# A change to a kernel

A Trainium2 kernel in raw Bass for eight cores. Each change is traced through the code before it is run; then its result is given, and at the end why.

## The inputs

From the reference program:

~~~python
kernel_name = 'mk_xattn_ffn_d1_seqx_r2_94c7ef'
~~~

The reference program's inputs, by name, type and shape, before any split over the cores:

~~~text
x: float32 [16, 224, 512]
ctx_1024: float32 [16, 750, 512]
mask_BxS2_ik0: int32 [16, 750]
L0_xattn_Wq: float32 [512, 512]
L0_xattn_bq: float32 [512]
L0_xattn_Wk: float32 [512, 512]
L0_xattn_bk: float32 [512]
L0_xattn_Wv: float32 [512, 512]
L0_xattn_bv: float32 [512]
L0_xattn_Wo: float32 [512, 512]
L0_xattn_bo: float32 [512]
L0_ffn_w_gate: float32 [2048, 512]
L0_ffn_w_up: float32 [2048, 512]
L0_ffn_w_down: float32 [512, 2048]
~~~

## The kernel

This version passes the check below. Parts that the changes do not touch are left out, as marked.

~~~python
from contextlib import ExitStack, contextmanager
import concourse.bass as bass
from concourse import mybir
ALU = mybir.AluOpType
ACT = mybir.ActivationFunctionType
AX = mybir.AxisListType
F32 = mybir.dt.float32
F32R = mybir.dt.float32r
BF16 = mybir.dt.bfloat16
I16 = mybir.dt.int16
I32 = mybir.dt.int32
CORES = 8
P = 128
BATCH, SQ, SK, H = 16, 224, 750, 512
B = BATCH // CORES
NH, HD = 16, 32
INNER = 2048
KC, IC = H // P, INNER // P
TOK = B * SQ
QT = SQ // 2
TILES = TOK // QT
WIN = 192
CH = WIN // 2
KEYS = B * WIN
STARTS = [SK - WIN, SK - 2 * WIN, SK - 3 * WIN, 0]
OVERLAP = 4 * WIN - SK
NWIN = len(STARTS)
PRODUCTS = ((0, 0), (0, 1), (1, 0))
QUADS = NH // 4
UNITS = B * QUADS
PARTS = 3
SCALE = HD ** -0.5
MASKED = -(2.0 ** 100)
MAGIC = 12582912.0
EPS = 1e-5
NBLK = INNER // 512
FREE = INNER * H // P
CHUNKS = 4
CF = FREE // CHUNKS
FFN_WEIGHTS = ("gate", "up", "down")
HALF = INNER // 2
def at_least(eng, sem, value):
    if value > 0:
        eng.wait_ge(sem, value)
def rows_of(j):
    return slice(j * HD, (j + 1) * HD)
@contextmanager
def cleared_semaphores(nc, tag):
    taken = []
    def sem(name):
        taken.append(nc.alloc_semaphore(name=tag + name))
        return taken[-1]
    yield sem
    nc.all_engine_barrier()
    nc.clear_and_free_semaphores(taken)
    nc.all_engine_barrier()
class Ternary:
    def __init__(self, nc, c, d, ctx):
        sem = lambda n: ctx.enter_context(nc.semaphore("t_" + n))
        self.nc, self.c, self.d = nc, c, d
        self.loaded = [[sem(f"loaded{m}_{k}") for k in range(CHUNKS)] for m in range(3)]
        self.summed, self.totalled, self.mean_chain = sem("summed"), sem("totalled"), sem("mean_chain")
        self.inverted, self.rounded = sem("inverted"), sem("rounded")
        self.scaled = [sem(f"scaled{k}") for k in range(CHUNKS)]
        self.done = [[sem(f"done{m}_{k}") for k in range(CHUNKS)] for m in range(3)]
    def raw(self, m, k):
        return self.c["raw"][m % 2][:, k * CF:(k + 1) * CF]
    def load(self, sp, m, k):
        if m == 2:
            sp.wait_ge(self.done[0][k], 1)
        sp.dma_start(self.raw(m, k), self.d[FFN_WEIGHTS[m]][:, k * CF:(k + 1) * CF]).then_inc(self.loaded[m][k], 16)
    def magnitude(self, act, m, k, junk):
        at_least(act, self.summed, CHUNKS * m + k)
        act.wait_ge(self.loaded[m][k], 16)
        self.nc.scalar.activation(junk, self.raw(m, k), ACT.Abs,
                                  accum_out=self.c["part"][:, m, k:k + 1]).then_inc(self.summed, 1)
    def total_of(self, m):
        return self.c["bank"][6][:, 480 + CHUNKS * m:480 + CHUNKS * (m + 1)]
    def total(self, pe, m):
        pe.wait_ge(self.summed, CHUNKS * (m + 1))
        self.nc.tensor.matmul(self.total_of(m), self.c["ones"][:], self.c["part"][:, m, :], start=True, stop=True,
                              skip_group_check=True).then_inc(self.totalled, 1)
    def mean(self, dve, m):
        c, nc = self.c, self.nc
        dve.wait_ge(self.totalled, m + 1)
        nc.vector.tensor_reduce(c["wsum"][:, m:m + 1], self.total_of(m), AX.X, ALU.add).then_inc(self.mean_chain, 1)
        dve.wait_ge(self.mean_chain, 2 * m + 1)
        nc.vector.tensor_scalar(c["wmean"][:, m:m + 1], c["wsum"][:, m:m + 1], 1.0 / (INNER * H), 1e-5,
                                ALU.mult, ALU.max).then_inc(self.mean_chain, 1)
        dve.wait_ge(self.mean_chain, 2 * m + 2)
        nc.vector.reciprocal(c["winv"][:, m:m + 1], c["wmean"][:, m:m + 1]).then_inc(self.inverted, 1)
    def integers(self, act, m, k):
        act.wait_ge(self.inverted, m + 1)
        self.nc.scalar.activation(self.chunk(m, k).bitcast(I16), self.raw(m, k), ACT.Copy,
                                  scale=self.c["winv"][:, m:m + 1]).then_inc(self.scaled[k], 1)
    def signs(self, dve, m, k):
        dve.wait_ge(self.scaled[k], 1)
        t = self.chunk(m, k)
        self.nc.vector.tensor_scalar(t, t.bitcast(I16), -1.0, 1.0, ALU.max, ALU.min).then_inc(self.done[m][k], 1)
    def ternary(self, dve, m, k):
        t, nth = self.chunk(m, k), CHUNKS * m + k + 1
        dve.wait_ge(self.inverted, m + 1)
        self.nc.vector.tensor_scalar(t.bitcast(I16), self.raw(m, k), self.c["winv"][:, m:m + 1], 1.0,
                                     ALU.mult, ALU.min).then_inc(self.rounded, 1)
        dve.wait_ge(self.rounded, nth)
        self.nc.vector.tensor_scalar(t, t.bitcast(I16), -1.0, None, ALU.max).then_inc(self.done[m][k], 1)
    def ready(self, pe, m):
        for k in range(CHUNKS):
            pe.wait_ge(self.done[m][k], 1)
    def chunk(self, m, k):
        return self.flat(m)[:, k * CF:(k + 1) * CF]
    def flat(self, m):
        return self.c[FFN_WEIGHTS[m]].rearrange("p a n -> p (a n)")
class Ffn:
    CA, CB = 7, 8
    def __init__(self, nc, c, d, tern, ctx, tile):
        sem = lambda n: ctx.enter_context(nc.semaphore("m_" + n))
        self.nc, self.c, self.d, self.tern, self.att = nc, c, d, tern, None
        room = c["raw"][1][0:QT]
        take = lambda at, n: room[:, at:at + n]
        self.h = take(0, INNER)
        self.sl = [take(INNER + i * 512, 512) for i in range(2)]
        self.hq = [take(INNER + 1024 + i * INNER // 2, INNER // 2).bitcast(BF16) for i in range(2)]
        self.y = [take(2 * INNER + 1024 + i * H, H) for i in range(2)]
        at = 2 * INNER + 1024 + 2 * H
        self.hi = take(at + IC * QT // 2, INNER // 2).bitcast(I16)
        self.hqT = c["raw"][1][:, at:at + IC * QT // 2].bitcast(BF16).rearrange("p (k t) -> p k t", t=QT)
        spare = c["late_x"]
        self.xn = spare[0:QT, 0:H]
# ... lines 130 to 138 left out
        self.hmax, self.hclip, self.hs = tile("hmax", [QT, NBLK + 1], F32), tile("hclip", [QT, 1], F32), tile("hs", [QT, 2], F32)
        bank = c["bank"]
        self.pT, self.pX, self.pG, self.pU, self.pD = bank[6], bank[7], bank[0:2], bank[2:4], bank[5]
        self.pH, self.pH0, self.pH1 = (bank[i].bitcast(BF16).rearrange("p (k t) -> p k t", t=P) for i in (4, 6, 7))
        self.turned_x = self.pT.bitcast(BF16)[:, 0:KC * QT].rearrange("p (c t) -> p c t", c=KC)
        self.a_ready = sem("a_ready")
# ... lines 145 to 154 left out
    def store(self, sp):
        for t in range(TILES - 1):
            sp.wait_ge(self.y_ready, t + 1)
            sp.dma_start(self.d["out"][t * QT:(t + 1) * QT, :], self.y[t % 2]).then_inc(self.y_stored[t % 2], 16)
        self.store_last(sp, 0)
    def all_stored(self, sp):
        sp.wait_ge(self.y_stored[0], 16 * TILES // 2)
        sp.wait_ge(self.y_stored[1], 16 * (TILES // 2 + 1))
    def store_last(self, eng, g):
        eng.wait_ge(self.y_ready, TILES + g)
        at = slice(g * H // 2, (g + 1) * H // 2)
        eng.dma_start(self.d["out"][(TILES - 1) * QT:TILES * QT, at], self.y[(TILES - 1) % 2][:, at]).then_inc(self.y_stored[1], 16)
    def biased(self, pool, t):
        pool.wait_ge(self.c["bo_loaded"], 16)
        pool.wait_ge(self.c["normed"], TILES)
        self.nc.gpsimd.tensor_tensor(self.x1[t], self.x1[t], self.c["bo"][0:QT, :], ALU.add).then_inc(self.x_biased, 1)
    def power(self, pool, t):
        pool.wait_ge(self.veps_ready, t + 1)
        pool.wait_ge(self.x_biased, TILES)
        self.nc.gpsimd.tensor_tensor(self.rstd[:], self.veps[:], self.c["half"][0:QT, 0:1], ALU.pow).then_inc(self.rstd_ready, 1)
    def project(self, pe, t):
        pe.wait_ge(self.c["wo_loaded"], 16)
        if self.att:
            pe.wait_ge(self.att["o_taken"], QUADS if t < 2 else UNITS)
        at_least(pe, self.x1_ready, t)
        for k in range(KC):
            ins = self.nc.tensor.matmul(self.pX[0:QT, :], self.c["oT"][:, k, t * QT:(t + 1) * QT], self.c["wo"][:, k, :],
                                        start=(k == 0), stop=(k == KC - 1))
        ins.then_inc(self.a_ready, 1)
    def turn_x(self, pe, t):
        pe.wait_ge(self.xq_ready, t + 1)
        at_least(pe, self.xq_placed, t)
        pe.wait_ge(self.tern.mean_chain, 5)
        for k in range(KC):
            ins = self.nc.tensor.transpose(self.turned_x[:, k, :], self.xq[t % 2][:, k * P:(k + 1) * P], self.c["ident_bf"][0:QT, 0:QT])
        ins.then_inc(self.xq_turned, 1)
    def gate_up(self, pe, t, n):
        if n == 0:
            pe.wait_ge(self.xq_placed, t + 1)
        if t == 0 and n == 0:
            self.tern.ready(pe, 1)
            if self.att:
                pe.wait_ge(self.att["p_ready"], 2 * UNITS)
        at_least(pe, self.h_ready, NBLK * t + n - 1)
        for pout, w in ((self.pG, self.c["gate"]), (self.pU, self.c["up"])):
            for k in range(KC):
                ins = self.nc.tensor.matmul(pout[n % 2][0:QT, :], self.xqT[t % 2][:, k, :], w[:, k, n * 512:(n + 1) * 512],
                                       start=(k == 0), stop=(k == KC - 1))
        ins.then_inc(self.gu_ready, 1)
    def hidden_bank(self, t, g):
        return (self.pH, self.pH0)[g if t == TILES - 1 else 0]
    def turn_h(self, pe, t, g):
        pe.wait_ge(self.hq_ready, 2 * t + g + 1)
        if g == 0 or t == TILES - 1:
# ... lines 209 to 212 left out
            if self.att:
                pe.wait_ge(self.att["o_taken"], UNITS)
        else:
            pe.wait_ge(self.h_placed, 2 * t + 1)
        for k in range(8):
            at = (8 * g + k) * P
            out = self.pH1 if (t, g) == (TILES - 1, 0) and k >= 4 else self.hidden_bank(t, g)
            ins = self.nc.tensor.transpose(out[:, k, 0:QT], self.hq[t % 2][:, at:at + P], self.c["ident_bf"][0:QT, 0:QT])
        ins.then_inc(self.h_turned, 1)
    def down(self, pe, t):
        if t == 0:
            self.tern.ready(pe, 2)
        pe.wait_ge(self.h_placed, 2 * t + 2)
        at_least(pe, self.y_ready, t)
        for k in range(IC):
            ins = self.nc.tensor.matmul(self.pD[0:QT, :], self.hqT[:, k, :], self.c["down"][:, k, :], start=(k == 0), stop=(k == IC - 1))
        ins.then_inc(self.d_ready, 1)
    def down_last(self, pe):
# ... lines 231 to 233 left out
        for part in range(2):
            pe.wait_ge(self.h_placed, 2 * t + part + 1)
            pe.wait_ge(self.h_rest_placed, 1)
            for g, out in enumerate((self.pD, self.pG[0])):
                for k in range(part * IC // 2, (part + 1) * IC // 2):
                    ins = self.nc.tensor.matmul(out[0:QT, 0:H // 2], self.hqT[:, k, :], self.c["down"][:, k, g * H // 2:(g + 1) * H // 2],
                                                start=(k == 0), stop=(k == IC - 1))
                if part == 1:
                    ins.then_inc(self.d_ready, 1)
    def place_x(self, act, t):
        act.wait_ge(self.xq_turned, t + 1)
        at_least(act, self.gu_ready, NBLK * (t - 1))
        self.nc.scalar.activation(self.xqT[t % 2], self.turned_x, ACT.Copy).then_inc(self.xq_placed, 1)
    def silu(self, act, t, n):
        act.wait_ge(self.gu_ready, NBLK * t + n + 1)
        at_least(act, self.h_ready, NBLK * t + n - 1)
        self.nc.scalar.activation(self.sl[n % 2], self.pG[n % 2][0:QT, :], ACT.Silu, scale=self.gu[t][:, 0:1]).then_inc(self.sl_ready, 1)
    def place_h(self, act, t, g):
        act.wait_ge(self.h_turned, 2 * t + g + 1)
        if g == 0:
            at_least(act, self.d_ready, t)
        self.nc.scalar.activation(self.hqT[:, 8 * g:8 * g + 8, :], self.hidden_bank(t, g)[:, :, 0:QT], ACT.Copy).then_inc(self.h_placed, 1)
    def place_first(self, act):
        act.wait_ge(self.h_turned, 2 * TILES - 1)
        act.wait_ge(self.d_ready, TILES - 1)
        self.nc.scalar.activation(self.hqT[:, 0:4, :], self.pH[:, 0:4, 0:QT], ACT.Copy).then_inc(self.h_placed, 1)
    def place_second(self, dve):
        dve.wait_ge(self.h_turned, 2 * TILES - 1)
        dve.wait_ge(self.d_ready, TILES - 1)
        self.nc.vector.tensor_copy(self.hqT[:, 4:8, :], self.pH1[:, 4:8, 0:QT]).then_inc(self.h_rest_placed, 1)
    def scale_h(self, act, t, g):
        act.wait_ge(self.chain_b, self.CB * t + self.CB)
        self.nc.scalar.activation(self.hi[:, g * HALF:(g + 1) * HALF], self.h[:, g * HALF:(g + 1) * HALF], ACT.Copy,
                                  scale=self.hs[:, 1:2]).then_inc(self.h_scaled[g], 1)
    def residual(self, dve, t):
        dve.wait_ge(self.a_ready, t + 1)
        dve.wait_ge(self.x_biased, t + 1)
        self.nc.vector.tensor_tensor(self.x1[t], self.pX[0:QT, :], self.x1[t], ALU.add).then_inc(self.x1_ready, 1)
    def moments(self, dve, t):
        dve.wait_ge(self.x1_ready, t + 1)
        self.nc.vector.bn_stats(self.stats[:], self.x1[t])
        self.nc.vector.drain()
        self.nc.vector.bn_aggr(self.mv[:], self.stats[:]).then_inc(self.chain_a, 1)
        dve.wait_ge(self.chain_a, self.CA * t + 1)
        self.nc.vector.tensor_scalar(self.veps[:], self.mv[:, 1:2], EPS, None, ALU.add).then_inc(self.veps_ready, 1)
    def scaled(self, dve, t):
        dve.wait_ge(self.rstd_ready, t + 1)
        self.nc.vector.tensor_scalar(self.xn, self.x1[t], self.mv[:, 0:1], self.rstd[:], ALU.subtract, ALU.mult).then_inc(self.chain_a, 1)
        dve.wait_ge(self.chain_a, self.CA * t + 2)
        self.nc.vector.tensor_reduce(self.amax[:], self.xn, AX.X, ALU.max, apply_absolute_value=True).then_inc(self.chain_a, 1)
# ... lines 284 to 297 left out
    def gated(self, dve, t, n):
        if n in (0, 2):
            at_least(dve, self.hq_ready, 2 * t - 1 + n // 2 if t else 0)
        dve.wait_ge(self.sl_ready, NBLK * t + n + 1)
        self.nc.vector.tensor_tensor(self.h[:, n * 512:(n + 1) * 512], self.sl[n % 2], self.pU[n % 2][0:QT, :], ALU.mult).then_inc(self.h_ready, 1)
    def largest(self, dve, t, n):
        dve.wait_ge(self.h_ready, NBLK * t + n + 1)
        self.nc.vector.tensor_reduce(self.hmax[:, n:n + 1], self.h[:, n * 512:(n + 1) * 512], AX.X, ALU.max,
                                apply_absolute_value=True).then_inc(self.chain_b, 1)
# ... lines 307 to 318 left out
    def quantised_h(self, dve, t, g):
        dve.wait_ge(self.h_scaled[g], t + 1)
        at_least(dve, self.h_turned, 2 * (t - 2) + g + 1)
        at = slice(g * HALF, (g + 1) * HALF)
        self.nc.vector.tensor_scalar(self.hq[t % 2][:, at], self.hi[:, at], 127.0, None, ALU.min).then_inc(self.hq_ready, 1)
    def result(self, dve, t):
        dve.wait_ge(self.d_ready, t + 1)
        dve.wait_ge(self.dq_ready, t + 1)
        at_least(dve, self.y_stored[t % 2], 16 * (t // 2))
        self.nc.vector.scalar_tensor_tensor(out=self.y[t % 2], in0=self.pD[0:QT, :], scalar=self.dq[t][:], in1=self.x1[t],
                                       op0=ALU.mult, op1=ALU.add).then_inc(self.y_ready, 1)
    def result_last(self, dve, g):
        t = TILES - 1
        dve.wait_ge(self.d_ready, TILES + g)
        dve.wait_ge(self.dq_ready, TILES)
        dve.wait_ge(self.y_stored[1], 16 * (TILES // 2 - 1))
        at = slice(g * H // 2, (g + 1) * H // 2)
        out = (self.pD, self.pG[0])[g]
        self.nc.vector.scalar_tensor_tensor(out=self.y[t % 2][:, at], in0=out[0:QT, 0:H // 2], scalar=self.dq[t][:], in1=self.x1[t][:, at],
                                            op0=ALU.mult, op1=ALU.add).then_inc(self.y_ready, 1)
    def pool_early(self, pool, n):
        if n == 0:
            for t in range(TILES):
                self.biased(pool, t)
        if n == 4:
            self.power(pool, 0)
        if n == 5:
            self.power(pool, 1)
    def scale_last(self, dve):
        dve.wait_ge(self.chain_b, self.CB * TILES)
        self.nc.vector.tensor_scalar(self.hi[:, HALF:], self.h[:, HALF:], self.hs[:, 1:2], 127.0, ALU.mult, ALU.min).then_inc(self.h_scaled[1], 1)
    def pool_main(self, pool):
        self.power(pool, 2)
        self.power(pool, 3)
    def pe_early(self, pe, n):
        if n == 4:
            self.project(pe, 0)
        if n == 5:
            self.project(pe, 1)
            self.tern.total(pe, 2)
        if n == 6:
            self.turn_x(pe, 0)
# ... lines 361 to 382 left out
    def act_early(self, act, n):
        if n == 7:
            self.place_x(act, 0)
            self.nc.scalar.activation(self.unused[:], self.c["half"][0:QT, 0:1], ACT.Silu)
# ... lines 387 to 413 left out
    def dve_early(self, dve, n):
        if n == 4:
            self.residual(dve, 0)
            self.moments(dve, 0)
        if n == 5:
            self.scaled(dve, 0)
            self.quantised(dve, 0)
            self.tern.mean(dve, 2)
            self.residual(dve, 1)
        if n == 6:
            self.moments(dve, 1)
            self.scaled(dve, 1)
    def dve_main(self, dve):
        for t in range(TILES):
            self.gated(dve, t, 0)
            if t == 0:
                self.quantised(dve, 1)
            else:
                self.quantised_h(dve, t - 1, 1)
            self.gated(dve, t, 1)
            self.largest(dve, t, 0)
            self.largest(dve, t, 1)
            if t == 1:
                self.tern.signs(dve, 2, 3)
            if t in (1, 2):
                self.quantised(dve, t + 1)
            if t > 1:
                self.result(dve, t - 2)
            self.gated(dve, t, 2)
            self.largest(dve, t, 2)
            if t == 0:
                self.tern.signs(dve, 2, 0)
            if t < 2:
                self.residual(dve, t + 2)
                self.moments(dve, t + 2)
            self.gated(dve, t, 3)
            self.largest(dve, t, 3)
            self.hidden_scale(dve, t)
            if t < 2:
                self.scaled(dve, t + 2)
            if t == TILES - 1:
                self.scale_last(dve)
            self.quantised_h(dve, t, 0)
            if t == 0:
                self.tern.signs(dve, 2, 1)
                self.tern.signs(dve, 2, 2)
        self.quantised_h(dve, TILES - 1, 1)
        self.place_second(dve)
        self.result(dve, TILES - 2)
        for g in range(2):
            self.result_last(dve, g)
class Attention:
    def __init__(self, nc, c, d, ctx):
        sem = lambda n: ctx.enter_context(nc.semaphore("a_" + n))
        self.nc, self.c, self.d = nc, c, d
        bank = c["bank"]
        self.pK, self.pX, self.pQ, self.pV = bank[0:4], bank[4:8], bank[4:8], bank[4:8]
        self.pM = bank[7][0:CH, 508:508 + 2 * B]
        self.pS, self.pE = c["banks"][0:QT, 0:4, 0:2 * WIN], c["banks"][0:CH, 0:4, :]
        self.pN = bank[6].bitcast(BF16)[:, 0:B * SQ]
        self.pO = bank[4:6]
        self.x_loaded = [sem(f"x_loaded{b}") for b in range(B)]
        self.ctx_loaded = [sem(f"ctx_loaded{k}") for k in range(KC)]
        self.row_loaded, self.counted, self.flagged, self.constant = sem("row_loaded"), sem("counted"), sem("flagged"), sem("constant")
        self.wq_loaded, self.wv_loaded, self.mask_loaded = sem("wq_loaded"), sem("wv_loaded"), sem("mask_loaded")
        self.bias_loaded, self.bv_loaded = sem("bias_loaded"), sem("bv_loaded")
        self.stat_done, self.veps_ready, self.rstd_ready = sem("stat_done"), sem("veps_ready"), sem("rstd_ready")
        self.ident_bf_done, self.picked, self.turned, self.placed = sem("ident_bf_done"), sem("picked"), sem("turned"), sem("placed")
        self.q_ready, self.q_taken = sem("q_ready"), sem("q_taken")
        self.wq_high, self.wq_low, self.xT_low = sem("wq_high"), sem("wq_low"), sem("xT_low")
        self.wv_high, self.wv_low = sem("wv_high"), sem("wv_low")
        self.general = None
    def window(self, sem):
        self.mask_ready, self.col_ready, self.col_taken = sem("mask_ready"), sem("col_ready"), sem("col_taken")
        self.ctx_high, self.ctx_low = sem("ctx_high"), sem("ctx_low")
        self.k_ready, self.k_taken, self.v_ready, self.v_taken = sem("k_ready"), sem("k_taken"), sem("v_ready"), sem("v_taken")
        self.s_ready, self.max_done = sem("s_ready"), sem("max_done")
        self.parted, self.nm_turned, self.nm_placed = sem("parted"), sem("nm_turned"), sem("nm_placed")
        self.e_ready, self.p_ready, self.o_ready = sem("e_ready"), sem("p_ready"), sem("o_ready")
        self.inverted, self.o_taken = sem("inverted"), sem("o_taken")
    def first_loads(self, sp):
        c, d = self.c, self.d
        sp.dma_start(c["mask_row"], d["mask"].rearrange("b k -> (b k)").rearrange("(a n) -> a n", a=1)).then_inc(self.row_loaded, 16)
        self.load_keys(sp, 0)
        for b in range(B):
            self.load_x(sp, b)
        self.load_keys(sp, 1)
    def load_keys(self, sp, k):
        c, d = self.c, self.d
        sp.dma_start(c["kc"][:, k, :], d["kc"][k]).then_inc(self.ctx_loaded[k], 16)
    def load_x(self, sp, b):
        c, d = self.c, self.d
        at = slice(2 * b * H, 2 * (b + 1) * H)
        sp.dma_start(c["x"][:, at], d["x"][:, at]).then_inc(self.x_loaded[b], 16)
    def load_mask(self, sp, w, loaded):
        sp.wait_ge(self.constant, 7)
        for b in range(B):
            sp.dma_start(self.c["mask_i"][0:P:HD, b, :], self.d["mask"][b:b + 1, STARTS[w]:STARTS[w] + WIN].to_broadcast([P // HD, WIN])).then_inc(loaded, 16)
    def next_loads(self, sp):
        c, d = self.c, self.d
        self.load_keys(sp, 2)
        self.load_keys(sp, 3)
        sp.dma_start(c["wq"], d["wq"].rearrange("p (c n) -> p c n", c=KC)).then_inc(self.wq_loaded, 16)
        sp.dma_start(c["bias"][:], d["bias"]).then_inc(self.bias_loaded, 16)
        self.load_mask(sp, 0, self.mask_loaded)
        sp.dma_start(c["bv"][:], d["bv"].to_broadcast([CH, H])).then_inc(self.bv_loaded, 16)
        sp.dma_start(c["wv"], d["wv"].rearrange("p (c n) -> p c n", c=KC)).then_inc(self.wv_loaded, 16)
    def load_bo(self, sp):
        sp.dma_start(self.c["bo"][0:QT, :], self.d["bo"].to_broadcast([QT, H])).then_inc(self.c["bo_loaded"], 16)
    def late_loads(self, sp):
        c, d = self.c, self.d
        sp.dma_start(c["wo"][:], d["wo"].rearrange("p (c n) -> p c n", c=KC)).then_inc(c["wo_loaded"], 16)
    def pool_constants(self, pool):
# ... lines 527 to 534 left out
        nc.gpsimd.memset(c["mask_i"][:], 0).then_inc(self.constant, 1)
        nc.gpsimd.memset(c["mxs"][:], 0.0).then_inc(self.constant, 1)
    def pool_power(self, pool):
        pool.wait_ge(self.constant, 7)
        pool.wait_ge(self.veps_ready, 1)
        self.nc.gpsimd.tensor_tensor(self.c["rstd"][:], self.c["veps"][:], self.c["half"][0:QT, 0:TILES], ALU.pow).then_inc(self.rstd_ready, 1)
    def count(self, act):
        act.wait_ge(self.row_loaded, 16)
        self.nc.scalar.activation(self.c["scrap_row"], self.c["mask_row"].rearrange("a (b k) -> a b k", b=B)[:, :, 0:STARTS[0]], ACT.Abs,
                                  accum_out=self.c["early"][:]).then_inc(self.counted, 1)
    def flag(self, dve):
        dve.wait_ge(self.counted, 1)
        self.nc.vector.tensor_scalar(self.c["flag"][:], self.c["early"][:], 0.0, None, ALU.not_equal).then_inc(self.flagged, 1)
        dve.wait_ge(self.flagged, 1)
    def norm(self, dve):
# ... lines 550 to 559 left out
        dve.wait_ge(self.constant, 7)
        nc.vector.tensor_copy(c["ident_bf"][:], c["ident"][:]).then_inc(self.ident_bf_done, 1)
        nc.vector.tensor_reduce(c["pick4"][:], c["ident"][:].rearrange("p (j r) -> p r j", r=HD)[:, 0:PARTS * QUADS, :], AX.X, ALU.add
                                ).then_inc(self.picked, 1)
        dve.wait_ge(self.picked, 1)
        nc.vector.tensor_reduce(c["pick1"][:], c["pick4"][:].rearrange("p (t q) -> p q t", t=PARTS), AX.X, ALU.add).then_inc(self.picked, 1)
        dve.wait_ge(self.picked, 2)
        nc.vector.tensor_copy(c["pick"][:], c["pick1"][:].rearrange("p (q a) -> p q a", a=1).to_broadcast([P, QUADS, CH])).then_inc(self.picked, 1)
        dve.wait_ge(self.rstd_ready, 1)
        for j in range(TILES):
            nc.vector.tensor_scalar(c["xhat"][:, j * H:(j + 1) * H], c["x"][:, j * H:(j + 1) * H], c["mv"][:, j, 0:1], c["rstd"][:, j:j + 1],
                                    ALU.subtract, ALU.mult).then_inc(c["normed"], 1)
    def mask_rows(self, dve, loaded, w):
        nc, c = self.nc, self.c
        dve.wait_ge(loaded, 16 * B)
        nc.vector.tensor_scalar(c["mbias"][:], c["mask_i"][:].rearrange("p b (a k) -> p b a k", a=1).to_broadcast([P, B, 2, WIN]),
                                0.0, MASKED, ALU.is_equal, ALU.mult).then_inc(self.mask_ready, 1)
        if w == NWIN - 1:
            dve.wait_ge(self.mask_ready, 1)
            nc.vector.memset(c["mbias"][:, :, :, WIN - OVERLAP:WIN], MASKED).then_inc(self.mask_ready, 1)
    def mask_columns(self, dve):
        dve.wait_ge(self.col_ready, 1)
        self.nc.vector.tensor_copy(self.c["mcol"][:], self.pM).then_inc(self.col_taken, 1)
    def keys(self, dve, m):
        dve.wait_ge(self.k_ready, m + 1)
        dve.wait_ge(self.bias_loaded, 16)
        self.nc.vector.tensor_scalar(self.c["kT"][:, m, :], self.pK[m][:, 0:KEYS], self.c["bias"][:, KC + m:KC + m + 1], None,
                                     ALU.add).then_inc(self.k_taken, 1)
    def values(self, dve, j):
        dve.wait_ge(self.v_ready, j + 1)
        dve.wait_ge(self.bv_loaded, 16)
        self.nc.vector.tensor_tensor(self.c["v"][:, j, :], self.pV[j][0:CH, :], self.c["bv"][:], ALU.add).then_inc(self.v_taken, 1)
    def largest(self, dve, i, b, g, mx):
        dve.wait_ge(self.s_ready, i + 1)
        out = mx[:, b, :, 4 * g:4 * g + 4].rearrange("q a j -> q j a")
        self.nc.vector.tensor_reduce(out, self.pS.rearrange("q j (a k) -> q j a k", a=2), AX.X, ALU.max, negate=True).then_inc(self.max_done, 1)
    def parts(self, dve, b, done):
        nc, c = self.nc, self.c
        at_least(dve, self.max_done, done)
        of = c["mx"][:, b].rearrange("q a (g j) -> q a j g", j=4)
        rest = c["mx_rest"][:, b].rearrange("q a (g j) -> q a j g", j=4)
        to = [c["mxs"][:, b].rearrange("q a (j r) -> q a j r", r=HD)[:, :, :, t * QUADS:(t + 1) * QUADS] for t in range(PARTS)]
        nc.vector.tensor_copy(to[0], of).then_inc(self.parted, 1)
        dve.wait_ge(self.parted, 4 * b + 1)
        nc.vector.tensor_tensor(rest, of, to[0], ALU.subtract).then_inc(self.parted, 1)
        nc.vector.tensor_tensor(to[1], of, to[0], ALU.subtract).then_inc(self.parted, 1)
        dve.wait_ge(self.parted, 4 * b + 3)
        nc.vector.tensor_tensor(to[2], rest, to[1], ALU.subtract).then_inc(self.parted, 1)
    def place_maxima(self, dve):
        dve.wait_ge(self.nm_turned, B)
        self.nc.vector.tensor_copy(self.c["nmT"][:].rearrange("p b t -> p (b t)"), self.pN).then_inc(self.nm_placed, 1)
    def normalise(self, dve, n):
        nc, c = self.nc, self.c
        b, g = place(n)
        dve.wait_ge(self.o_ready, n + 1)
        nc.vector.reciprocal(c["rs"][:, n % 2, :], self.pO[n % 2][:, SQ:2 * SQ]).then_inc(self.inverted, 1)
        dve.wait_ge(self.inverted, n + 1)
        nc.vector.tensor_tensor(c["oT"][:, g, b * SQ:(b + 1) * SQ], self.pO[n % 2][:, 0:SQ], c["rs"][:, n % 2, :], ALU.mult).then_inc(self.o_taken, 1)
    def place_x(self, act, j):
        act.wait_ge(self.turned, j + 1)
        self.nc.scalar.activation(self.c["xT_parts"][0][:, :, j * QT:(j + 1) * QT], self.pX[j][:, 0:KC * QT].rearrange("p (c t) -> p c t", c=KC),
                                  ACT.Copy).then_inc(self.placed, 1)
    def wq_to_high(self, act):
        act.wait_ge(self.wq_loaded, 16)
        for half in range(2):
            of = slice(half * KC // 2, (half + 1) * KC // 2)
            self.nc.scalar.activation(self.c["wq_parts"][0][:, of], self.c["wq"][:, of], ACT.Copy).then_inc(self.wq_high, 1)
    def wq_to_low(self, dve, half):
        dve.wait_ge(self.wq_high, half + 1)
        of = slice(half * KC // 2, (half + 1) * KC // 2)
        self.nc.vector.tensor_tensor(self.c["wq_parts"][1][:, of], self.c["wq"][:, of], self.c["wq_parts"][0][:, of].bitcast(F32),
                                     ALU.subtract).then_inc(self.wq_low, 1)
    def wv_to_high(self, act):
        act.wait_ge(self.wv_loaded, 16)
        self.nc.scalar.activation(self.c["wv_parts"][0], self.c["wv"], ACT.Copy).then_inc(self.wv_high, 1)
    def wv_to_low(self, dve):
        dve.wait_ge(self.wv_high, 1)
        self.nc.vector.tensor_tensor(self.c["wv_parts"][1], self.c["wv"], self.c["wv_parts"][0].bitcast(F32), ALU.subtract).then_inc(self.wv_low, 1)
    def ctx_to_high(self, act):
        act.wait_ge(self.k_ready, KC)
        self.nc.scalar.activation(self.c["ctx_parts"][0], self.c["ctxT"], ACT.Copy).then_inc(self.ctx_high, 1)
    def ctx_to_low(self, dve):
        dve.wait_ge(self.ctx_high, 1)
        dve.wait_ge(self.k_ready, KC)
        self.nc.vector.tensor_tensor(self.c["ctx_parts"][1], self.c["ctxT"], self.c["ctx_parts"][0].bitcast(F32), ALU.subtract).then_inc(self.ctx_low, 1)
    def x_low(self, dve, j):
        dve.wait_ge(self.placed, j + 1)
        at = slice(j * QT, (j + 1) * QT)
        self.nc.vector.tensor_tensor(self.c["xT_parts"][1][:, :, at], self.pX[j][:, 0:KC * QT].rearrange("p (c t) -> p c t", c=KC),
                                     self.c["xT_parts"][0][:, :, at].bitcast(F32), ALU.subtract).then_inc(self.xT_low, 1)
    def queries(self, act, m):
        act.wait_ge(self.q_ready, m + 1)
        act.wait_ge(self.bias_loaded, 16)
        self.nc.scalar.activation(self.c["qT"][:, m, :], self.pQ[m][:, 0:TOK], ACT.Identity,
                                  bias=self.c["bias"][:, m:m + 1]).then_inc(self.q_taken, 1)
    def exponentials(self, act, n, half):
        b, g = place(n)
        act.wait_ge(self.e_ready, n + 1)
        act.wait_ge(self.col_taken, 1)
        at_least(act, self.o_ready, n - 1)
        self.nc.scalar.activation(self.c["p"][n % 2][:, half], self.pE[:, :, half * SQ:(half + 1) * SQ], ACT.Exp, scale=SCALE,
                                  bias=self.c["mcol"][:, B * b + half:B * b + half + 1]).then_inc(self.p_ready, 1)
    def turn(self, pe, j):
        pe.wait_ge(self.constant, 7)
        pe.wait_ge(self.c["normed"], j + 1)
        for k in range(KC):
            ins = self.nc.tensor.transpose(self.pX[j][:, k * QT:(k + 1) * QT], self.c["xhat"][:, j * H + k * P:j * H + (k + 1) * P],
                                           self.c["ident"][0:QT, 0:QT])
        ins.then_inc(self.turned, 1)
    def pe_queries(self, pe, m):
        if m == 0:
            pe.wait_ge(self.wq_high, 2)
            pe.wait_ge(self.xT_low, TILES)
        if m == 3 and not self.general:
            pe.wait_ge(self.col_taken, 1)
        for i, (a, b) in enumerate(PRODUCTS):
            for k in range(KC):
                if m == 0 and a == 1 and k % 2 == 0:
                    pe.wait_ge(self.wq_low, k // 2 + 1)
                ins = self.nc.tensor.matmul(self.pQ[m][:, 0:TOK], self.c["wq_parts"][a][:, k, m * P:(m + 1) * P], self.c["xT_parts"][b][:, k, :],
                                            start=(i == 0 and k == 0), stop=(i == 2 and k == KC - 1))
        ins.then_inc(self.q_ready, 1)
    def pe_keys(self, pe, k):
        pe.wait_ge(self.ctx_loaded[k], 16)
        for m in range(KC):
            ins = self.nc.tensor.matmul(self.pK[m][:, 0:KEYS], self.c["wk"][:, k, m * P:(m + 1) * P], self.c["ctxT"][:, k, :],
                                        start=(k == 0), stop=(k == KC - 1))
            if k == KC - 1:
                ins.then_inc(self.k_ready, 1)
    def pe_values(self, pe, j, ks):
        if ks[0] == 0:
            pe.wait_ge(self.wv_low, 1)
            pe.wait_ge(self.ctx_low, 1)
            if not self.general:
                pe.wait_ge(self.q_taken, j + 1)
            if j == 3:
                pe.wait_ge(self.col_taken, 1)
        for k in ks:
            for i, (a, b) in enumerate(PRODUCTS):
                ins = self.nc.tensor.matmul(self.pV[j][0:CH, :], self.c["ctx_parts"][a][:, k, j * CH:(j + 1) * CH], self.c["wv_parts"][b][:, k, :],
                                            start=(k == 0 and i == 0), stop=(k == KC - 1 and i == 2))
        if ks[-1] == KC - 1:
            ins.then_inc(self.v_ready, 1)
    def turn_mask(self, pe, written):
        pe.wait_ge(self.mask_ready, written)
        for j in range(2 * B):
            ins = self.nc.tensor.matmul(self.pM[:, j:j + 1], self.c["mbias"][0:1, j // 2, 0, (j % 2) * CH:(j % 2 + 1) * CH],
                                        self.c["ones_bf"][0:1, 0:1], start=True, stop=True, skip_group_check=True)
        ins.then_inc(self.col_ready, 1)
    def scores(self, pe, i, b, g):
        c = self.c
        pe.wait_ge(self.q_taken, g + 1)
        if i == 0:
            pe.wait_ge(self.k_taken, KC)
            pe.wait_ge(self.col_taken, 1)
        at_least(pe, self.max_done, i)
        for j in range(4):
            self.nc.tensor.matmul(self.pS[:, j, :], c["ones_bf"][j * HD:j * HD + 1, 0:QT],
                                  c["mbias"][j * HD:j * HD + 1, b].rearrange("p a k -> p (a k)"), start=True, stop=False, skip_group_check=True)
        for a in range(2):
            at = b * SQ + a * QT
            for j in range(4):
                ins = self.nc.tensor.matmul(self.pS[:, j, a * WIN:(a + 1) * WIN], c["qT"][rows_of(j), g, at:at + QT],
                                            c["kT"][rows_of(j), g, b * WIN:(b + 1) * WIN], start=False, stop=True, skip_group_check=True)
        ins.then_inc(self.s_ready, 1)
    def turn_maxima(self, pe, b):
        pe.wait_ge(self.parted, 4 * (b + 1))
        pe.wait_ge(self.ident_bf_done, 1)
        if b == 0:
            pe.wait_ge(self.v_taken, 2 * B)
        for a in range(2):
            at = b * SQ + a * QT
            ins = self.nc.tensor.transpose(self.pN[:, at:at + QT], self.c["mxs"][:, b, a, :], self.c["ident_bf"][0:QT, 0:QT])
        ins.then_inc(self.nm_turned, 1)
    def turned_scores(self, pe, n):
        c = self.c
        b, g = place(n)
        if n == 0:
            pe.wait_ge(self.nm_placed, 1)
            pe.wait_ge(self.picked, 3)
        at_least(pe, self.p_ready, 2 * n)
        for half in range(2):
            at = b * WIN + half * CH
            for j in range(4):
                self.nc.tensor.matmul(self.pE[:, j, half * SQ:(half + 1) * SQ], c["kT"][rows_of(j), g, at:at + CH],
                                      c["qT"][rows_of(j), g, b * SQ:(b + 1) * SQ], start=True, stop=False, skip_group_check=True)
            for j in range(4):
                ins = self.nc.tensor.matmul(self.pE[:, j, half * SQ:(half + 1) * SQ], c["pick"][rows_of(j), g, :],
                                            c["nmT"][rows_of(j), b, :], start=False, stop=True, skip_group_check=True)
        ins.then_inc(self.e_ready, 1)
    def weigh(self, pe, n):
        c = self.c
        b, g = place(n)
        pe.wait_ge(self.p_ready, 2 * n + 2)
        at_least(pe, self.o_taken, n - 1)
        if n == 0:
            pe.wait_ge(self.v_taken, 2 * B)
        out = self.pO[n % 2]
        for half in range(2):
            for j in range(4):
                at = (4 * g + j) * HD
                self.nc.tensor.matmul(out[rows_of(j), 0:SQ], c["v"][:, 2 * b + half, at:at + HD], c["p"][n % 2][:, half, j, :],
                                      start=(half == 0), stop=(half == 1), skip_group_check=True)
        for half in range(2):
            for j in range(4):
                ins = self.nc.tensor.matmul(out[rows_of(j), SQ:2 * SQ], c["ones"][0:CH, 0:HD], c["p"][n % 2][:, half, j, :],
                                            start=(half == 0), stop=(half == 1), skip_group_check=True)
        ins.then_inc(self.o_ready, 1)
def place(n):
    return n // QUADS, n % QUADS
def flag_phase(nc, p):
    with nc.Block() as block:
        @block.sync
        def _(sp):
            p.first_loads(sp)
        @block.gpsimd
        def _(pool):
            p.pool_constants(pool)
        @block.vector
        def _(dve):
            p.flag(dve)
        @block.scalar
        def _(act):
            p.count(act)
SCORES = ((0, 0), (1, 0), (0, 1), (1, 1), (0, 2), (1, 2), (0, 3), (1, 3))
def fast_phase(nc, c, p, ffn, tern, ctx):
    sem = lambda n: ctx.enter_context(nc.semaphore("f_" + n))
    p.window(sem)
    ffn.att = {"o_taken": p.o_taken, "p_ready": p.p_ready}
    with nc.Block() as block:
# ... lines 790 to 802 left out
        @block.gpsimd
        def _(pool):
            p.pool_power(pool)
            for n in range(UNITS):
                ffn.pool_early(pool, n)
            ffn.pool_main(pool)
        @block.scalar
        def _(act):
            for j in range(TILES):
                p.place_x(act, j)
            p.wq_to_high(act)
            p.ctx_to_high(act)
            p.queries(act, 0)
            p.wv_to_high(act)
            p.queries(act, 1)
            tern.magnitude(act, 0, 0, tern.chunk(0, 0))
            p.queries(act, 2)
            tern.magnitude(act, 0, 1, tern.chunk(0, 1))
            p.queries(act, 3)
            for k in (2, 3):
                tern.magnitude(act, 0, k, tern.chunk(0, k))
            for k in range(CHUNKS):
                tern.magnitude(act, 1, k, c["turning"][:, 0:CF // 2].bitcast(BF16))
            act.wait_ge(tern.summed, 2 * CHUNKS)
            for n in range(UNITS):
                for half in range(2):
                    p.exponentials(act, n, half)
                if n in (2, 3, 4, 5):
                    tern.magnitude(act, 2, n - 2, tern.chunk(2, n - 2))
                ffn.act_early(act, n)
            ffn.act_main(act)
        @block.vector
        def _(dve):
            p.norm(dve)
            for j in range(TILES):
                p.x_low(dve, j)
            for half in range(2):
                p.wq_to_low(dve, half)
            p.mask_rows(dve, p.mask_loaded, 0)
            for m in range(KC):
                p.keys(dve, m)
            p.mask_columns(dve)
            p.ctx_to_low(dve)
            p.wv_to_low(dve)
            for i, (b, g) in enumerate(SCORES):
                p.largest(dve, i, b, g, c["mx"])
                if i >= 3 and i % 2 == 1:
                    p.values(dve, i // 2 - 1)
                if i == 4:
                    tern.mean(dve, 0)
                if i in (4, 5):
                    tern.ternary(dve, 0, i - 4)
                if i == 6:
                    p.parts(dve, 0, 7)
            p.parts(dve, 1, 8)
            p.values(dve, 3)
            p.place_maxima(dve)
            for n in range(UNITS):
                if n == 0:
                    tern.ternary(dve, 0, 2)
                    tern.ternary(dve, 0, 3)
                    tern.mean(dve, 1)
                p.normalise(dve, n)
                if n < CHUNKS:
                    tern.ternary(dve, 1, n)
                ffn.dve_early(dve, n)
            ffn.dve_main(dve)
        @block.tensor
        def _(pe):
            p.pe_keys(pe, 0)
            p.pe_keys(pe, 1)
            p.pe_keys(pe, 2)
            for j in range(TILES):
                p.turn(pe, j)
            p.pe_keys(pe, 3)
            p.pe_queries(pe, 0)
            p.turn_mask(pe, 1)
            p.pe_queries(pe, 1)
            p.scores(pe, 0, *SCORES[0])
            p.pe_queries(pe, 2)
            p.scores(pe, 1, *SCORES[1])
            p.pe_queries(pe, 3)
            for i in range(2, UNITS):
                p.scores(pe, i, *SCORES[i])
                if i == 6:
                    pe.wait_ge(tern.mean_chain, 1)
                p.pe_values(pe, (i - 2) // 2, (0, 1) if i % 2 == 0 else (2, 3))
                if i == 4:
                    tern.total(pe, 0)
            p.pe_values(pe, 3, (0, 1, 2, 3))
            for b in range(B):
                p.turn_maxima(pe, b)
            for n in range(UNITS + 1):
                if n < UNITS:
                    p.turned_scores(pe, n)
                if n == 0:
                    tern.total(pe, 1)
                if n > 0:
                    p.weigh(pe, n - 1)
                    ffn.pe_early(pe, n - 1)
            ffn.pe_main(pe)
def general_start(nc, c, p):
    with nc.Block() as block:
        @block.sync
        def _(sp):
            p.next_loads(sp)
        @block.gpsimd
        def _(pool):
            p.pool_power(pool)
        @block.vector
        def _(dve):
            p.norm(dve)
            for j in range(TILES):
                p.x_low(dve, j)
            for half in range(2):
                p.wq_to_low(dve, half)
            p.wv_to_low(dve)
        @block.scalar
        def _(act):
            for j in range(TILES):
                p.place_x(act, j)
            p.wq_to_high(act)
            for m in range(KC):
                p.queries(act, m)
            p.wv_to_high(act)
        @block.tensor
        def _(pe):
            for j in range(TILES):
                p.turn(pe, j)
            for m in range(KC):
                p.pe_queries(pe, m)
def general_window(nc, c, p, w, weights):
    with cleared_semaphores(nc, f"g{weights}{w}_") as sem:
        p.window(sem)
        written = 2 if w == NWIN - 1 else 1
        loaded, kept, chain = sem("loaded"), sem("kept"), sem("chain")
        with nc.Block() as block:
            @block.sync
            def _(sp):
                sp.wait_ge(p.mask_loaded, 16 * B)
                p.load_mask(sp, w, loaded)
                for k in range(KC):
                    sp.wait_ge(p.ctx_loaded[k], 16)
                    sp.dma_start(c["ctxT"][:, k, :], p.d["ctx"][w, k * P:(k + 1) * P, :]).then_inc(p.general[k], 16)
            @block.vector
            def _(dve):
# ... lines 949 to 951 left out
                p.mask_columns(dve)
                if not weights:
                    for i, (b, g) in enumerate(SCORES):
                        p.largest(dve, i, b, g, c["mx_now"] if w else c["mx"])
                    if w:
                        dve.wait_ge(p.max_done, UNITS)
                        nc.vector.tensor_tensor(c["mx"][:].rearrange("q b a h -> q (b a h)"), c["mx"][:].rearrange("q b a h -> q (b a h)"),
                                                c["mx_now"][:].rearrange("q b a h -> q (b a h)"), ALU.min).then_inc(kept, 1)
                else:
                    p.ctx_to_low(dve)
                    for j in range(2 * B):
                        p.values(dve, j)
                    for b in range(B):
                        p.parts(dve, b, 0)
                    p.place_maxima(dve)
                    for n in range(UNITS):
                        dve.wait_ge(p.o_ready, n + 1)
                        kept_o = c["acc"][:, n, :]
                        if w == 0:
                            nc.vector.tensor_copy(kept_o, p.pO[n % 2][:, 0:2 * SQ]).then_inc(p.o_taken, 1)
                        else:
                            nc.vector.tensor_tensor(kept_o, kept_o, p.pO[n % 2][:, 0:2 * SQ], ALU.add).then_inc(p.o_taken, 1)
                        if w == NWIN - 1:
                            b, g = place(n)
                            dve.wait_ge(p.o_taken, n + 1)
                            nc.vector.reciprocal(c["rs"][:, n % 2, :], kept_o[:, SQ:2 * SQ]).then_inc(chain, 1)
                            dve.wait_ge(chain, n + 1)
                            dve.wait_ge(p.v_ready, 2 * B)
                            nc.vector.tensor_tensor(c["oT"][:, g, b * SQ:(b + 1) * SQ], kept_o[:, 0:SQ], c["rs"][:, n % 2, :], ALU.mult)
            @block.scalar
            def _(act):
                if weights:
                    p.ctx_to_high(act)
                    for n in range(UNITS):
                        for half in range(2):
                            p.exponentials(act, n, half)
            @block.tensor
            def _(pe):
                for k in range(KC):
                    pe.wait_ge(p.general[k], 16 * (w + 1 + NWIN * weights))
                    p.pe_keys(pe, k)
                p.turn_mask(pe, written)
                if not weights:
                    for i, (b, g) in enumerate(SCORES):
                        p.scores(pe, i, b, g)
                else:
                    for j in range(2 * B):
                        p.pe_values(pe, j, (0, 1, 2, 3))
                    for b in range(B):
                        p.turn_maxima(pe, b)
                    for n in range(UNITS):
                        p.turned_scores(pe, n)
                        p.weigh(pe, n)
def general_ffn(nc, c, p, f, tern):
    with nc.Block() as block:
        @block.sync
        def _(sp):
            p.load_bo(sp)
            p.late_loads(sp)
            for m in range(3):
                for k in range(CHUNKS):
                    tern.load(sp, m, k)
        @block.scalar
        def _(act):
            for m in range(3):
                for k in range(CHUNKS):
                    tern.magnitude(act, m, k, tern.chunk(m, k))
        @block.tensor
        def _(pe):
            for m in range(3):
                at_least(pe, tern.mean_chain, 2 * m)
                tern.total(pe, m)
        @block.vector
        def _(dve):
            for m in range(2):
                tern.mean(dve, m)
                for k in range(CHUNKS):
                    tern.ternary(dve, m, k)
    with nc.Block() as block:
        @block.sync
        def _(sp):
            f.store(sp)
        @block.gpsimd
        def _(pool):
            for n in range(UNITS):
                f.pool_early(pool, n)
            f.pool_main(pool)
        @block.tensor
        def _(pe):
            f.project(pe, 0)
            f.project(pe, 1)
            f.turn_x(pe, 0)
            f.pe_main(pe)
        @block.scalar
        def _(act):
            f.act_early(act, UNITS - 1)
            f.act_main(act)
        @block.vector
        def _(dve):
            for n in range(UNITS):
                f.dve_early(dve, n)
            f.dve_main(dve)
def build(nc, d):
    c = {}
    with ExitStack() as ctx:
        def keep(name, shape, dtype):
            c[name] = ctx.enter_context(nc.sbuf_tensor(name + "_kept", shape, dtype))
            return c[name]
        def under(name, columns):
            with nc.sbuf_tensor(name + "_kept", [P, columns], F32R) as part:
                c[name] = part[:]
        sem = lambda n: ctx.enter_context(nc.semaphore("c_" + n))
        keep("ident", [P, P], F32)
        keep("ident_bf", [P, P], BF16)
        keep("ones", [P, P], F32)
        keep("ones_bf", [P, QT], BF16)
# ... lines 1068 to 1085 left out
        keep("mx_rest", [QT, B, 2, NH], F32)
        keep("mxs", [QT, B, 2, P], BF16)
        keep("nmT", [P, B, SQ], BF16)
        keep("rs", [P, 2, SQ], F32)
        for name in ("wsum", "wmean", "winv"):
            keep(name, [P, 3], F32)
# ... lines 1092 to 1107 left out
        c["xT"] = c["turning"][:, TILES * H:].rearrange("p (c t) -> p c t", c=KC)
        c["p"] = [c["turning"][0:CH, i * 8 * SQ:(i + 1) * 8 * SQ].rearrange("k (a j t) -> k a j t", a=2, j=4) for i in range(2)]
        under("wv_low", KC * H)
        keep("wv_or_o", [P, KC * H], F32)
# ... lines 1112 to 1118 left out
        c["scrap_row"] = c["raw0"][0:1, 2048:2048 + B * STARTS[0]].rearrange("a (b k) -> a b k", b=B)
        c["acc"] = c["raw1"][:, 0:UNITS * 2 * SQ].rearrange("p (n t) -> p n t", n=UNITS)
        c["gate"] = keep("gate_bf", [P, KC, INNER], BF16)[:]
        under("v_high", KC * (H + KEYS))
# ... lines 1123 to 1129 left out
        c["banks"] = ctx.enter_context(nc.psum_tensor("banks", [P, 8, 512], F32))
        c["bank"] = [c["banks"][:, i, :] for i in range(8)]
        for name in ("wo_loaded", "bo_loaded", "normed"):
            c[name] = sem(name)
        def tile(name, shape, dtype):
            return ctx.enter_context(nc.sbuf_tensor("m_" + name, shape, dtype))
# ... lines 1136 to 1143 left out
        with nc.Else():
            ffn.att, att.general = None, window_loaded
            general_start(nc, c, att)
            for weights in range(2):
# ... lines 1148 to 1151 left out
_NAMES = {"x": "x", "ctx": "ctx_1024", "mask": "mask_BxS2_ik0", "wq": "L0_xattn_Wq", "bq": "L0_xattn_bq", "wk": "L0_xattn_Wk",
          "bk": "L0_xattn_bk", "wv": "L0_xattn_Wv", "bv": "L0_xattn_bv", "wo": "L0_xattn_Wo", "bo": "L0_xattn_bo",
          "gate": "L0_ffn_w_gate", "up": "L0_ffn_w_up", "down": "L0_ffn_w_down"}
def kernel(**inputs):
# ... lines 1156 to 1159 left out
    def by_rows(w):
        return np.ascontiguousarray(w.reshape(-1, P, w.shape[1]).transpose(1, 0, 2).reshape(P, -1))
# ... lines 1162 to 1166 left out
    for core in range(CORES):
# ... lines 1168 to 1175 left out
    d = {n[3:]: nc.dram_tensor(n, v.shape, mybir.dt.from_np(v.dtype), kind="ExternalInput").ap() for n, v in maps[0].items()}
    d["out"] = nc.dram_tensor("out_0", (TOK, H), F32, kind="ExternalOutput").ap()
    build(nc, d)
    r = run_bass_kernel_spmd(nc, maps, core_ids=list(range(CORES)))
    return np.concatenate([r.results[core]["out_0"].reshape(B, SQ, H) for core in range(CORES)], axis=0)
~~~

## The check

Each version is built for the chip and then run in the instruction-level simulator with its race detector on. The run must end, and the outputs must be finite and agree with the reference within bounds. A version can fail by a data race, a semaphore race, a deadlock, NaN or inf, wrong values, a read of memory that it has not written, or a refusal by the build. The simulator fills memory that was never written with NaN and refuses most reads of bytes that still belong to an earlier tile.

## Change 1, to the kernel above

~~~diff
--- before.py
+++ after.py
@@ -470,7 +470,7 @@
         self.pK, self.pX, self.pQ, self.pV = bank[0:4], bank[4:8], bank[4:8], bank[4:8]
         self.pM = bank[7][0:CH, 508:508 + 2 * B]
         self.pS, self.pE = c["banks"][0:QT, 0:4, 0:2 * WIN], c["banks"][0:CH, 0:4, :]
-        self.pN = bank[6].bitcast(BF16)[:, 0:B * SQ]
+        self.pN = c["banks"][:, 0:2 * B, 448:448 + QT // 2].bitcast(BF16)
         self.pO = bank[4:6]
         self.x_loaded = [sem(f"x_loaded{b}") for b in range(B)]
         self.ctx_loaded = [sem(f"ctx_loaded{k}") for k in range(KC)]
@@ -607,7 +607,7 @@
         nc.vector.tensor_tensor(to[2], rest, to[1], ALU.subtract).then_inc(self.parted, 1)
     def place_maxima(self, dve):
         dve.wait_ge(self.nm_turned, B)
-        self.nc.vector.tensor_copy(self.c["nmT"][:].rearrange("p b t -> p (b t)"), self.pN).then_inc(self.nm_placed, 1)
+        self.nc.vector.tensor_copy(self.c["nmT"][:].rearrange("p b (a t) -> p (b a) t", a=2), self.pN).then_inc(self.nm_placed, 1)
     def normalise(self, dve, n):
         nc, c = self.nc, self.c
         b, g = place(n)
@@ -725,11 +725,11 @@
     def turn_maxima(self, pe, b):
         pe.wait_ge(self.parted, 4 * (b + 1))
         pe.wait_ge(self.ident_bf_done, 1)
-        if b == 0:
-            pe.wait_ge(self.v_taken, 2 * B)
+        pe.wait_ge(self.k_taken, KC)
+        if not self.general:
+            pe.wait_ge(self.max_done, UNITS)
         for a in range(2):
-            at = b * SQ + a * QT
-            ins = self.nc.tensor.transpose(self.pN[:, at:at + QT], self.c["mxs"][:, b, a, :], self.c["ident_bf"][0:QT, 0:QT])
+            ins = self.nc.tensor.transpose(self.pN[:, 2 * b + a, :], self.c["mxs"][:, b, a, :], self.c["ident_bf"][0:QT, 0:QT])
         ins.then_inc(self.nm_turned, 1)
     def turned_scores(self, pe, n):
         c = self.c
@@ -846,7 +846,7 @@
             p.wv_to_low(dve)
             for i, (b, g) in enumerate(SCORES):
                 p.largest(dve, i, b, g, c["mx"])
-                if i >= 3 and i % 2 == 1:
+                if i in (3, 5):
                     p.values(dve, i // 2 - 1)
                 if i == 4:
                     tern.mean(dve, 0)
@@ -855,11 +855,12 @@
                 if i == 6:
                     p.parts(dve, 0, 7)
             p.parts(dve, 1, 8)
-            p.values(dve, 3)
             p.place_maxima(dve)
+            p.values(dve, 2)
             for n in range(UNITS):
                 if n == 0:
                     tern.ternary(dve, 0, 2)
+                    p.values(dve, 3)
                     tern.ternary(dve, 0, 3)
                     tern.mean(dve, 1)
                 p.normalise(dve, n)
@@ -889,13 +890,16 @@
                 p.pe_values(pe, (i - 2) // 2, (0, 1) if i % 2 == 0 else (2, 3))
                 if i == 4:
                     tern.total(pe, 0)
-            p.pe_values(pe, 3, (0, 1, 2, 3))
+            p.pe_values(pe, 3, (0,))
             for b in range(B):
                 p.turn_maxima(pe, b)
+            p.pe_values(pe, 3, (1,))
             for n in range(UNITS + 1):
                 if n < UNITS:
                     p.turned_scores(pe, n)
                 if n == 0:
+                    p.pe_values(pe, 3, (2, 3))
+                    pe.wait_ge(p.v_taken, 3)
                     tern.total(pe, 1)
                 if n > 0:
                     p.weigh(pe, n - 1)
~~~

### Trace

1. The hunks in order.
 - `pN` moves from bank 6 to banks 0-3, fp32 columns 448:504, seen as bf16 [128, 4, 112].
 - `place_maxima` views `nmT` as [128, 4, 112].
 - `turn_maxima` loses the wait on `v_taken` and gains waits on `k_taken` and, in the fast path, `max_done`. Its output index becomes `2 * b + a`.
 - The DVE loop calls `values` at i = 3 and 5 only. `values(2)` follows `place_maxima`, and `values(3)` sits between `ternary(0,2)` and `ternary(0,3)`.
 - PE splits `pe_values(3)` into k = 0, k = 1 and k = 2,3 around `turn_maxima` and `turned_scores(0)`, and waits for `v_taken` 3 before `total(1)`.

2. Shape and legality of the new `pN`. `QT` = 112, so `QT // 2` = 56 fp32, which is 224 bytes or 112 bf16. The byte offset 448·4 = 1792 is a word boundary and 1792 + 224 = 2016 < 2048, so each slice stays in one bank. `mxs[:, b, a, :]` is [112, 128], and its transpose is [128, 112], as indexed. The Trainium skill's PSUM page says a 2-byte transpose writes pairs as aligned words; unit step, an even run and an aligned start put every element at its own address. DVE only reads bf16 from PSUM, which is allowed, and writes `nmT` in SBUF. The view `"p b (a t) -> p (b a) t"` has steps 224 and 112, which merge to one step of 112. Index 2b+a lands at column a·112 of batch b, the same place as the old `at = b * SQ + a * QT`.

3. Is anything in banks 0-3 still live when the transposes write? `pK` uses 0:384, and `wait_ge(self.k_taken, KC)` requires four `keys` reads to finish. `pS` uses 0:384; its reader `largest` increments `max_done` once per i = 0..7. The new wait for 8 therefore covers the last reader, `largest` 7. `parts(0)` sits at i = 6, before that reader, but it waits only for 7, which `largest` 6 supplies, so DVE reaches i = 7. PE issues `scores(7)` inside the loop before `turn_maxima`, so 8 is reachable. No DVE read of these banks remains in flight.

4. Does the transpose's clearing of the bank bits harm an accumulation? The score groups have all completed. `turned_scores` opens each region with `start=True` and writes columns 0:448, disjoint from 448:504. It first waits for `nm_placed` 1, which `place_maxima` increments after waiting for `nm_turned` 2. DVE's four-bank read therefore overlaps no PE write to banks 0-3. Meanwhile PE may execute `pe_values(3, (1,))`, which writes `pV[3]` = bank 7.

5. The split accumulation in bank 7. k = 0, i = 0 carries `start`; k = 3, i = 2 carries `stop`. Between them PE touches banks 0-3 only: four transposes and `turned_scores(0)`. `total(1)`, with its own `start=True`, comes after k = 2,3 and uses bank 6. Nothing clears bank 7 inside the group. The entry waits `wv_low`, `ctx_low`, `q_taken` 4 and `col_taken` occur at `ks[0] == 0`; the two later pieces are behind them on the same queue. `v_ready` 4 is incremented only by the last piece.

6. Counts of `v_taken`. i = 3 gives `values(0)`, i = 5 gives `values(1)`, then `values(2)`, then `values(3)`. PE waits for 3 before `total(1)`, which writes bank 6 columns 484:488, the bank of `pV[2]`. Value 3 means exactly that `values(2)` has finished. For `pV[2]` to be written, `pe.wait_ge(tern.mean_chain, 1)` at i = 6 still protects `total(0)`'s column range, and `v_ready` 3 comes at i = 7.

7. Possible cycle among the moved waits. DVE: `parts(1)`, `place_maxima`, `values(2)`, `ternary(0,2)`, `values(3)`, `ternary(0,3)`, `mean(1)`, `normalise(0)`. PE: transposes, k = 1, `turned_scores(0)`, k = 2,3, wait for 3, `total(1)`, `turned_scores(1)`, `weigh(0)`. `turned_scores(0)` needs `place_maxima`; `values(3)` needs k = 2,3, which needs only PE order; `mean(1)` needs `total(1)`, which needs `values(2)`. `turned_scores(1)` needs `p_ready` 2 from ACT, which needs `e_ready` 1. `weigh(0)` needs `v_taken` 4. Every edge points backwards.

8. The removed wait and other consumers. `weigh` at n = 0 keeps `wait_ge(self.v_taken, 2 * B)` = 4, so banks 4 and 5 are not overwritten and `v` is not read early. Later FFN users of bank 7, `project` from n = 4, follow `weigh(0)`. For `turn_maxima(0)` itself, the old reason was bank 6, which it no longer writes.

9. `e_ready` 1 now fires before the final V matmuls. Can ACT's `exponentials(0)` overwrite their inputs? `p[0]` is `turning[0:96, 0:1792]`. The inputs are `wv_parts` and `ctx_parts`; their exact placement in `build` is left out. Visible constraints help: `under("wv_low", ...)` and `under("v_high", ...)` are separate from `turning`. ACT already writes `turning[:, 0:1024]` through `magnitude(act, 1, ...)` with no V wait. A 1536-column `ctx_low` beginning at 1024 would enter `xT` at 2048, which `ctx_to_low` does not wait for queries to finish with. No overlap is shown. `p[1]` is written after `e_ready` 2, which follows k = 2,3 on PE.

10. `ternary(0,2)` now precedes `values(3)`. It writes gate chunk 2. ACT's `magnitude(act, 0, 2, tern.chunk(0, 2))` already writes those bytes after `queries(3)` without any V wait, so the passing version cannot hold V inputs there. ACT's write is ordered through `summed`, `totalled` and `inverted`. Chunk writes of `up` begin after `normalise(0)`, behind `weigh(0)`.

11. General path. `general` is set to `window_loaded`, so the `max_done` wait is skipped in the weights pass, where no scores are issued. `k_taken` is the new need; lines 949-951 of `general_window` are left out, though printed `scores` already waits for `k_taken` KC in that window form. All four `pe_values` are issued first, `turned_scores` waits for `nm_placed`, and `weigh(0)` for `v_taken` 4. Banks 4-7 stay untouched by `turn_maxima`.

12. The SP waits of `fast_phase` (lines 790-802) are left out, so its loads cannot be checked. The riskiest visible access is the transposes into banks 0-3 under former score data, closed by `pe.wait_ge(self.max_done, UNITS)`; next is `total(1)` in bank 6, closed by `pe.wait_ge(p.v_taken, 3)`. No fault was found in the printed lines, so the forecast is that the version passes.

Verdict before the run: it passes the check (chance of passing: 86 in 100).

### Result

The version passed the check. It also gave the right result on a Trainium2 chip.

## Why change 1 passed

A near version failed with a data race:

~~~text
PsumBankConflict: PSUM bank conflict (core 0): PE WRITE(banks) and the earlier DVE READ(banks) both use PSUM bank 6, partitions 0-31, and nothing orders them: the earlier instruction is DVE instruction #59 and engine PE is only synchronized with DVE instructions through #58.
Prior Instruction I-517 : DVE TensorTensor wait:S[a_bv_loaded]>=16 out=[dt.float32@v_kept_set+1024:[[2048, 96], [1, 512]]] in=[dt.float32@banks_set+3072:[[4096, 96], [1, 512]], dt.float32@bv_kept_set:[[512, 96], [1, 512]]] op=AluOpType.add  update:S[f_v_taken]++1
[cut]
~~~

From that version to this one:

~~~diff
--- before.py
+++ after.py
@@ -900,4 +900,5 @@
                 if n == 0:
                     p.pe_values(pe, 3, (2, 3))
+                    pe.wait_ge(p.v_taken, 3)
                     tern.total(pe, 1)
                 if n > 0:
~~~

The easiest place to break was bank 6. `values(dve, 2)` reads `pV[2]`, which is bank 6, and the change moves that read behind `place_maxima`. It also deletes the `v_taken` wait from `turn_maxima`. Yet `tern.total(pe, 1)` still writes bank 6 through `total_of`, and its only own wait is on `summed`, which ACT increments.

`pe.wait_ge(p.v_taken, 3)` directly before that call keeps it right. DVE calls `values` in the order 0, 1, 2, 3, each adding one, so a count of 3 means that the read of bank 6 has finished.

The near version lacks exactly this line. Its message reports a PE write against a DVE `TensorTensor` that reads `banks_set+3072`. Each bank holds 512 fp32 columns, so 3072 is the start of bank[6], which is `pV[2]`; the output `v_kept_set+1024` is `v[:, 2, :]`. That is `values(2)`. The message as shown is cut before the PE instruction. The code leaves only the matmul of `total(1)`: it is the one PE write to bank 6 between `pe_values(2)` and the wait for `v_taken` 4 in `weigh(0)`.

The rule comes from the message (one PSUM bank, nothing orders the two) and from the PSUM page of the Trainium skill, which asks for guarding by bank and quadrant.

In the kernel before the change, `pe.wait_ge(self.v_taken, 2 * B)` in `turn_maxima`, reached before `total(1)`, covered this.

The trace in hindsight. The forecast was right. Step 6 decided it: `v_taken` 3 means that `values(2)` has released bank 6 before `total(1)`; step 12 ranked that access only second, after the transposes.

Step 2 holds: in that view `b` steps by 224 and `a` by 112, and the two merge to one step of 112. No step of the trace is shown to be false.

Steps 9 and 10 rested partly on buffer placements in left-out lines of `build`, step 11 on left-out lines of `general_window`, and step 12 left the SP loads open. The pass shows no fault there on the path that ran; whether the run took the general path is not printed. The chip result is separate evidence.

To carry over. When a PSUM read is moved later and a wait on its counter is removed, check every later write by another engine to that bank, including small writes at other columns, for a wait that counts that particular read.
